# A change to a kernel

A Trainium2 kernel in raw Bass for eight cores. Each change is traced through the code before it is run; then its result is given, and at the end why.

## The inputs

From the reference program:

~~~python
kernel_name = 'mk_seq_postln_d1_jaxref_1024_7f197d'
~~~

The reference program's inputs, by name, type and shape, before any split over the cores:

~~~text
L0_attn_x: float32 [8, 2048, 1024]
L0_attn_W_qkv: float32 [3072, 1024]
L0_attn_b_qkv: float32 [3072]
L0_attn_W_gate: float32 [1024, 1024]
L0_attn_b_gate: float32 [1024]
L0_ffn_wqkv: float32 [2, 1024, 1536]
L0_ffn_q_scale: float32 [2, 64]
L0_ffn_k_scale: float32 [2, 64]
L0_ffn_wo: float32 [2, 512, 1024]
L0_ffn_ln_g: float32 [2, 1024]
L0_ffn_ln_b: float32 [2, 1024]
L0_ffn_w1: float32 [2, 1024, 5460]
L0_ffn_b1: float32 [2, 5460]
L0_ffn_w2: float32 [2, 2730, 1024]
L0_ffn_b2: float32 [2, 1024]
~~~

## The kernel

This version passes the check below. Parts that the changes do not touch are left out, as marked.

~~~python
import numpy as np
import ml_dtypes
from contextlib import ExitStack
import concourse.bass as bass
import concourse.mybir as mybir
from concourse.alu_op_type import AluOpType as OP
from concourse.bass_utils import run_bass_kernel_spmd
F32 = mybir.dt.float32
BF16 = mybir.dt.bfloat16
FP16 = mybir.dt.float16
AX = mybir.AxisListType
AF = mybir.ActivationFunctionType
BB = ml_dtypes.bfloat16
T, D, DJ = 2048, 1024, 8
NB, BT = 4, 512
XW = 16 + BT
HEADS, DH, INNER = 8, 64, 512
WIN = 512
HID = 2730
NPC = 22
TAIL = HID - 21 * 128
QK_SCALE = 8.0
NSTEP = 8
NSLOT = 5
NLOAD = 19
C_K, C_V, C_G, C_Q = 0, 8, 16, 24
C_L, C_LW = 32, 70
O_B1A, O_B1G, O_B2, O_LG, O_LB, O_KS, O_QS = 0, 22, 44, 52, 60, 68, 69
N_VEC = C_L + 2 * C_LW
SEM_NAMES = (
    "const_in", "x_in0", "x_in1", "x_in2", "x_in3", "wqkv_in", "wo_in", "tab_in",
    "slot_in0", "slot_in1", "slot_in2", "slot_in3", "slot_in4", "prep",
    "filled",
    "k_sb", "kv", "cum", "carry", "t1", "g_lin", "g_exp", "g_ln", "gate", "gated", "s_sum",
    "l_sq", "l_m2", "l_var", "l_ln", "l_rs", "l_mr", "l_mul", "l_ap", "hn", "halo",
    "x1_st0", "x1_st1", "x1_st2", "x1_st3",
    "z_sq", "ss_ln", "rn", "zn", "rot_a", "rot_b", "roped", "v_sb",
    "s_min", "p_exp", "den", "p_norm", "pt_in0", "pt_in1", "o_sb", "x2",
    "gelu", "hg", "x3",
    "x1_ld", "y_add", "out_st0", "out_st1", "out_st2", "out_st3",
) + tuple(f"wa_in{m}" for m in range(8))
def weave(main, side, lo=0.0, hi=1.0):
    out, n, k = [], len(main), 0
    for i, p in enumerate(main):
        out.append(p)
        f = ((i + 1) / n - lo) / (hi - lo)
        upto = len(side) if i == n - 1 else max(0, min(len(side), int(round(f * len(side)))))
        out += side[k:upto]
        k = max(k, upto)
    return out
def a0_pieces(b):
    return [("a0", b, m, x) for m in range(DJ) for x in "KVGQ"]
def ln_stats(kind, i):
    return [("lst", kind, i, j) for j in range(DJ)] + [("lch", kind, i)]
def qkv_pieces(n):
    out = []
    for c in range(DJ + 3):
        if c < DJ:
            out.append(("qk", n, c))
        if 1 <= c <= DJ:
            out.append(("ss", n, c - 1))
        if c >= 3:
            out.append(("ro", n, c - 3))
        if 2 <= c <= DJ + 1:
            out.append(("zn", n, c - 2))
        if c % 2 == 1 and c < DJ:
            out.append(("v", n, c // 2))
    return out
def attn_pieces(n):
    out = []
    for u in range(16 + 3):
        if u < 16:
            out.append(("sc", n, u))
        if 1 <= u <= 16:
            out.append(("nm", n, u - 1))
        if u >= 3:
            out.append(("av", n, u - 3))
            if (u - 3) % 4 == 3:
                out.append(("ot", n, (u - 3) // 4))
    return out
def w1_pieces(n):
    return [("w1", n, c, x) for c in range(NPC - 1) for x in "ga"] + [("w1", n, NPC - 1, "t")]
def w2_pieces(n):
    return [("w2", n, dc, h) for dc in range(DJ) for h in range(2)]
def build_order():
    o = []
    lap = [[("lap", b, jp) for jp in range(4)] for b in range(NB)]
    wo = [[("wo", n, m) for m in range(DJ)] for n in range(NSTEP)]
    hn = [[("hn", n, h) for h in range(2)] for n in range(NSTEP)]
    o += a0_pieces(0) + ln_stats("A", 0)
    o += weave(a0_pieces(1), lap[0] + qkv_pieces(0)) + ln_stats("A", 1)
    o += weave(a0_pieces(2), lap[1] + attn_pieces(0) + wo[0] + qkv_pieces(1)) + ln_stats("A", 2)
    o += weave(a0_pieces(3), lap[2] + attn_pieces(1)) + ln_stats("A", 3)
    o += lap[3] + ln_stats("F", 0) + hn[0]
    for n in range(NSTEP):
        l, b = n // NB, n % NB
        side = [("hal", n)]
        if n + 1 < NSTEP:
            side += wo[n + 1]
        if l == 1 and b > 0:
            side += fin_pieces(b - 1)
        o += weave(w1_pieces(n), side, 0.0, 0.5)
        if n + 1 < NSTEP:
            o += ln_stats("F", n + 1)
        if n + 2 < NSTEP:
            q = qkv_pieces(n + 2)
            o += q[:3] + [hn[n + 1][0]] + q[3:8] + [hn[n + 1][1]] + q[8:]
            o += weave(w2_pieces(n), attn_pieces(n + 2))
        else:
            o += weave(w2_pieces(n), hn[n + 1] if n + 1 < NSTEP else [])
    o += fin_pieces(NB - 1)
    return o
def fin_pieces(b):
    return [("yadd", b, h) for h in range(2)] + ln_stats("Y", b) + [("yap", b, j) for j in range(DJ)]
class Prog:
    def __init__(self, nc):
        self.nc = nc
        self.st = ExitStack()
        self.order = build_order()
        self._number()
        self._declare_dram()
        self._alloc()
        self.S = {n: self.st.enter_context(nc.semaphore(n)) for n in SEM_NAMES}
    def _number(self):
        self.F, self.RB, self.SQ = {}, {}, {}
        self.LQ, self.LAP, self.HC, self.NAP = {}, {}, {}, {}
        filled = ring = sq = lq = ap = halo = 0
        for p in self.order:
            k = p[0]
            if k in ("a0", "v", "wo", "w1") or (k == "w2" and p[3] == 0):
                self.RB[p[:3] if k == "w2" else p] = ring % 3
                ring += 1
            if k in ("a0", "lst", "qk", "ss", "zn", "v", "sc", "av", "wo", "w1") \
                    or (k == "w2" and p[3] == 1):
                filled += 1
                self.F[p] = filled
            if k in ("lst", "qk"):
                self.SQ[p] = sq % 4
                sq += 1
            if k == "lch":
                self.LQ[p[1:]] = lq
                self.LAP[p[1:]] = ap
                lq += 1
            if k in ("lap", "hn", "yap"):
                ap += 1
                self.NAP[p] = ap
            if k == "lap" and p[2] == 3 and p[1] < NB - 1:
                halo += 1
                self.HC["x1", p[1] + 1] = halo
            if k == "hal":
                n, b = p[1], p[1] % NB
                if b < NB - 1:
                    halo += 1
                    self.HC["x2", n + 1] = halo
                if 1 <= n < NB:
                    halo += 1
                    self.HC["x3", n] = halo
        for p in self.order:
            if p[0] == "lst":
                self.LQ[p[1:3]] = self.LQ[p[1], p[2]]
    def _declare_dram(self):
        nc = self.nc
        def inp(name, shape, dt=F32):
            return nc.dram_tensor(name, shape, dt, kind="ExternalInput").ap()
        self.dx = inp("xT", [NB, 128, DJ * BT])
        self.dwa = inp("wa", [8, 128, 4096])
        self.dwqkv = inp("wqkv_i", [2, 128, 12288])
        self.dwo = inp("wo_i", [2, 128, 4096])
        self.dw1 = inp("w1_i", [2, 11, 128, 4096])
        self.dw2 = inp("w2_i", [2, DJ, 128, NPC * 128])
        self.dvec = inp("vecs", [128, N_VEC])
        self.dtab = inp("rope", [NB, 128, 4 * BT], FP16)
        self.dmask = inp("mask", [128, 256], BF16)
        self.deye = inp("eye", [128, 128], BF16)
        self.dones = inp("onem", [128, 128], BF16)
        self.dbd = inp("bd", [128, 128], BF16)
        self.dsw = inp("sw", [128, 128], FP16)
        self.dout = nc.dram_tensor("outT", [D, T], F32, kind="ExternalOutput").ap()
        self.dx1 = nc.dram_tensor("x1h", [NB, 128, DJ * BT], BF16, kind="Internal").ap()
    def sb(self, name, cols, dtype=BF16):
        return self.st.enter_context(self.nc.sbuf_tensor(name, [128, cols], dtype))
    def _alloc(self):
        self.XT = self.sb("XT", DJ * NB * XW)
# ... lines 184 to 191 left out
        self.SQB = self.sb("SQB", 4 * BT)
# ... lines 193 to 196 left out
        self.P = self.sb("P", 2 * 1280)
        self.PT = self.sb("PT", 2 * 1280)
# ... lines 199 to 221 left out
        self.ONEM = self.sb("ONEM", 128)
        self.BD = self.sb("BD", 128)
        self.EYE = self.sb("EYE", 128)
        self.SW = self.sb("SW", 128, FP16)
        ps = self.st.enter_context(self.nc.psum_tensor("pR", [128, 3 * 512], F32))
        self.pS = self.st.enter_context(self.nc.psum_tensor("pS", [128, 2048], F32))
        self.pO = self.st.enter_context(self.nc.psum_tensor("pO", [128, 512], F32))
        self.ring = [ps[:, 512 * k:512 * (k + 1)] for k in range(3)]
        self.XTv = self.XT[:].rearrange("p (j b n) -> p j b n", j=DJ, b=NB)
    def x(self, j, b, shift=0):
        o = (j * NB + b) * XW + 16 - shift
        return self.XT[:, o:o + BT]
    def xs(self, j, b):
        return self.x(j, b, 1 if j >= 4 else 0)
    def xj(self, j0, j1, b, shift=0):
        return self.XTv[:, j0:j1, b, 16 - shift:XW - shift]
    def slot(self, i):
        return self.WA[:, 4096 * (i % NSLOT):4096 * (i % NSLOT + 1)]
    def hg(self, c):
        o = 4096 * NSLOT + 512 * c
        return self.WA[:, o:o + 512]
    def sbank(self, k):
        return self.pS[:, 512 * k:512 * (k + 1)]
    def vec(self, l, o):
        c = C_L + C_LW * l + o
        return self.VEC[:, c:c + 1]
    def kt(self, g, slot, lo, hi):
        o = (g * 2 + slot) * BT
        return self.KT[:, o + lo:o + hi]
    def lsrc(self, kind, i, j):
        if kind == "A":
            return self.SB[:, BT * j:BT * (j + 1)]
        if kind == "F":
            return self.xs(j, i % NB)
        return self.x(j, i)
    @staticmethod
    def window(n, t):
        return (4 - t if n % NB else 0), t + 1
    def pe(self, e):
        S, F = self.S, self.F
        free = [None, None, None]
        n_sc = n_zn = n_ss = n_ro = n_ln = n_ot = 0
        e.wait_ge(S["const_in"], 96)
        for p in self.order:
            k = p[0]
            if p in self.RB:
                r = self.RB[p]
                if free[r]:
                    e.wait_ge(S[free[r][0]], free[r][1])
                bank = self.ring[r]
            if k == "a0":
                _, b, m, x = p
                i = 8 * b + m
                if m == 0 and x == "K":
                    e.wait_ge(S[f"x_in{b}"], 16)
                if b == 0 and x == "K":
                    e.wait_ge(S[f"wa_in{m}"], 16)
                w0 = 4096 * m + 1024 * "KVGQ".index(x)
                for j in range(DJ):
                    ins = e.matmul(bank, self.WA[:, w0 + 128 * j:w0 + 128 * (j + 1)], self.x(j, b),
                                   start=(j == 0), stop=(j == DJ - 1))
                ins.then_inc(S["filled"], 1)
                free[r] = ({"K": "k_sb", "V": "kv", "G": "g_lin", "Q": "t1"}[x], i + 1)
            elif k == "lst":
                _, kind, i, j = p
                q = self.LQ[kind, i]
                if j == 0:
                    if n_sc:
                        e.wait_ge(S["p_exp"], 2 * n_sc)
                    if n_zn:
                        e.wait_ge(S["zn"], n_zn)
                        e.wait_ge(S["ss_ln"], n_ss)
                    if q:
                        e.wait_ge(S["l_mr"], q)
                e.wait_ge(S["l_sq"], 8 * q + j + 1)
                sq = self.SQB[:, BT * self.SQ[p]:BT * (self.SQ[p] + 1)]
                e.matmul(self.sbank(2), self.ONEM[:], self.lsrc(kind, i, j),
                         start=(j == 0), stop=(j == DJ - 1))
                e.matmul(self.sbank(3), self.ONEM[:], sq,
                         start=(j == 0), stop=(j == DJ - 1)).then_inc(S["filled"], 1)
                n_ln = q + 1
            elif k == "qk":
                _, n, c = p
                l, b = n // NB, n % NB
                if c == 0:
                    if l == 0:
                        e.wait_ge(S["l_ap"], self.NAP["lap", b, 3])
                        e.wait_ge(S["wqkv_in"], 48)
                        e.wait_ge(S["prep"], 6)
                        if b:
                            e.wait_ge(S["halo"], self.HC["x1", b])
                    else:
                        e.wait_ge(S["x3"], 8 * (b + 1))
                        e.wait_ge(S["wqkv_in"], 96)
                        if b:
                            e.wait_ge(S["halo"], self.HC["x3", b])
                    if n_sc:
                        e.wait_ge(S["p_exp"], 2 * n_sc)
                if c == 2 and n_ln:
                    e.wait_ge(S["l_mr"], n_ln)
                if c >= 3:
                    e.wait_ge(S["zn"], 8 * n + c - 2)
                elif n:
                    e.wait_ge(S["zn"], 8 * n)
                for j in range(DJ):
                    o = 1024 * c + 128 * j
                    ins = e.matmul(self.sbank(c % 3), self.WQKV[:, o:o + 128], self.xs(j, b),
                                   start=(j == 0), stop=(j == DJ - 1))
                ins.then_inc(S["filled"], 1)
            elif k == "ss":
                _, n, c = p
# ... lines 333 to 338 left out
                q = self.SQ["qk", n, c]
                e.matmul(self.sbank(3), self.BD[:], self.SQB[:, BT * q:BT * (q + 1)],
                         start=True, stop=True).then_inc(S["filled"], 1)
                n_ss += 1
            elif k == "ro":
                n_ro += 1
            elif k == "zn":
                _, n, c = p
                e.wait_ge(S["zn"], 8 * n + c + 1)
                if n_ro:
                    e.wait_ge(S["rot_b"], n_ro)
                if c == 0 and n_ot:
                    e.wait_ge(S["o_sb"], n_ot)
                e.matmul(self.pO[:], self.SW[:], self.ZN[:],
                         start=True, stop=True).then_inc(S["filled"], 1)
                n_zn += 1
            elif k == "v":
                _, n, t = p
                b = n % NB
                for j in range(DJ):
                    ins = e.matmul(bank, self.xs(j, b)[:, 128 * t:128 * (t + 1)],
                                   self.WQKV[:, 8192 + 512 * j:8192 + 512 * (j + 1)],
                                   start=(j == 0), stop=(j == DJ - 1))
                ins.then_inc(S["filled"], 1)
                free[r] = ("v_sb", 4 * n + t + 1)
            elif k == "sc":
# ... lines 365 to 368 left out
                if u == 0:
                    e.wait_ge(S["zn"], 8 * n + 8)
                    e.wait_ge(S["ss_ln"], 8 * n + 8)
                if n_ln:
                    e.wait_ge(S["l_mr"], n_ln)
                if n_sc:
                    e.wait_ge(S["p_exp"], 2 * n_sc)
                before, own = self.window(n, t)
                last = before + own - 1
# ... lines 378 to 388 left out
                for i, (kslot, lo, hi, o) in enumerate(parts):
                    ends = i == len(parts) - 1 or parts[i + 1][3] // 512 > o // 512
                    for hd in range(2):
                        h = slice(64 * hd, 64 * hd + 64)
                        ins = e.matmul(self.pS[:, 1024 * hd + o:1024 * hd + o + hi - lo],
                                       self.QT[h, BT * g + 128 * t:BT * g + 128 * (t + 1)],
                                       self.kt(g, kslot, lo, hi)[h, :], start=False, stop=ends)
                ins.then_inc(S["filled"], 1)
                n_sc += 1
            elif k == "av":
                _, n, u = p
                g, t = u // 4, u % 4
                U = 16 * n + u
                e.wait_ge(S["v_sb"], 4 * n + t + 1)
                if t == 0:
                    if n_ot:
                        e.wait_ge(S["o_sb"], n_ot)
                    e.wait_ge(S["rot_b"], n_ro)
                e.wait_ge(S[f"pt_in{U % 2}"], 16 * (U // 2 + 1))
                before, own = self.window(n, t)
                nch = before + own
                for kc in range(nch):
                    vt = 4 * (1 - n % 2) + t + kc if kc < before else 4 * (n % 2) + kc - before
                    for hd in range(2):
                        o = 1280 * (U % 2) + 128 * (nch * hd + kc)
                        ins = e.matmul(self.pO[64 * hd:64 * hd + 64, 128 * t:128 * (t + 1)],
                                       self.V[:, BT * vt + 64 * (2 * g + hd):
                                              BT * vt + 64 * (2 * g + hd + 1)],
                                       self.PT[:, o:o + 128], start=(kc == 0), stop=(kc == nch - 1))
                ins.then_inc(S["filled"], 1)
            elif k == "ot":
                n_ot += 1
            elif k == "wo":
                _, n, m = p
                if m == 0:
                    e.wait_ge(S["o_sb"], 4 * n + 4)
                    e.wait_ge(S["wo_in"], 16 * (n // NB + 1))
                for g in range(4):
                    ins = e.matmul(bank, self.WO[:, 1024 * g + 128 * m:1024 * g + 128 * (m + 1)],
                                   self.OT[:, BT * g:BT * (g + 1)], start=(g == 0), stop=(g == 3))
                ins.then_inc(S["filled"], 1)
                free[r] = ("x2", 8 * n + m + 1)
            elif k == "w1":
# ... lines 432 to 437 left out
                for j in range(DJ):
                    if c == 0 and x == "g":
                        e.wait_ge(S["hn"], 8 * n + j + 1)
                    ins = e.matmul(bank[0:wd, :],
                                   self.slot(i)[:, w0 + 128 * j:w0 + 128 * j + wd],
                                   self.HN[:, BT * j:BT * (j + 1)],
                                   start=(j == 0), stop=(j == DJ - 1))
                ins.then_inc(S["filled"], 1)
                free[r] = ("gelu" if x == "g" else "hg", NPC * n + c + 1)
            elif k == "w2":
                _, n, dc, h = p
                i = NLOAD * n + 11 + dc
                r = self.RB[p[:3]]
                bank = self.ring[r]
                if h == 0:
                    if free[r]:
                        e.wait_ge(S[free[r][0]], free[r][1])
                    e.wait_ge(S[f"slot_in{i % NSLOT}"], 16 * (i // NSLOT + 1))
                for pc in range(11 * h, 11 * h + 11):
                    if dc == 0:
                        e.wait_ge(S["hg"], NPC * n + pc + 1)
                    kk = 128 if pc < NPC - 1 else TAIL
                    ins = e.matmul(bank, self.slot(i)[0:kk, 128 * pc:128 * (pc + 1)],
                                   self.hg(pc)[0:kk, :], start=(pc == 0), stop=(pc == NPC - 1))
                if h == 1:
                    ins.then_inc(S["filled"], 1)
                    free[r] = ("x3", 8 * n + dc + 1)
    def act(self, e):
        S, F = self.S, self.F
        sq_user = [0, 0, 0, 0]
        e.wait_ge(S["const_in"], 96)
        e.wait_ge(S["prep"], 6)
        for p in self.order:
# ... lines 471 to 488 left out
                e.wait_ge(S["g_exp"], i + 1)
                e.activation(self.E, self.E, AF.Ln, bias=self.CST[:, 1:2]).then_inc(S["g_ln"], 1)
                e.wait_ge(S["g_ln"], i + 1)
                if i:
                    e.wait_ge(S["gated"], i)
                e.activation(self.GS, self.E, AF.Exp, scale=-1.0).then_inc(S["gate"], 1)
            elif k == "lst":
                _, kind, i, j = p
                q = self.LQ[kind, i]
                if kind == "A":
                    e.wait_ge(S["s_sum"], 8 * i + j + 1)
                elif kind == "F":
                    e.wait_ge(S["x2"], 8 * i + j + 1)
                    if j == 4 and i % NB:
                        e.wait_ge(S["halo"], self.HC["x2", i])
                else:
                    e.wait_ge(S["y_add"], 2 * i + j // 4 + 1)
                s = self.SQ[p]
                if sq_user[s]:
                    e.wait_ge(S["filled"], sq_user[s])
                e.activation(self.SQB[:, BT * s:BT * (s + 1)], self.lsrc(kind, i, j),
                             AF.Square).then_inc(S["l_sq"], 1)
                sq_user[s] = F[p]
            elif k == "lch":
                _, kind, i = p
                q = self.LQ[kind, i]
                e.wait_ge(S["filled"], F["lst", kind, i, DJ - 1])
                if q:
                    e.wait_ge(S["l_rs"], q)
                e.activation(self.V1[:], self.sbank(2), AF.Square).then_inc(S["l_m2"], 1)
                e.wait_ge(S["l_var"], q + 1)
                e.activation(self.V1[:], self.V1[:], AF.Ln).then_inc(S["l_ln"], 1)
                e.wait_ge(S["l_ln"], q + 1)
                if self.LAP[kind, i]:
                    e.wait_ge(S["l_ap"], self.LAP[kind, i])
                e.activation(self.RH[:] if kind == "F" else self.R[:], self.V1[:], AF.Exp,
                             scale=-0.5).then_inc(S["l_rs"], 1)
            elif k == "qk":
# ... lines 527 to 529 left out
                if sq_user[s]:
                    e.wait_ge(S["filled"], sq_user[s])
                e.activation(self.SQB[:, BT * s:BT * (s + 1)], self.sbank(c % 3),
                             AF.Square).then_inc(S["z_sq"], 1)
                sq_user[s] = F["ss", n, c]
            elif k == "ss":
# ... lines 536 to 539 left out
                if m >= 2:
                    e.wait_ge(S["zn"], m - 1)
                e.activation(rn, self.sbank(3), AF.Ln, bias=self.CST[:, 2:3]).then_inc(S["ss_ln"], 1)
                e.wait_ge(S["ss_ln"], m + 1)
                e.activation(rn, rn, AF.Exp, scale=-0.5).then_inc(S["rn"], 1)
            elif k == "v":
# ... lines 546 to 548 left out
                e.copy(self.V[:, BT * vt:BT * (vt + 1)],
                       self.ring[self.RB[p]]).then_inc(S["v_sb"], 1)
            elif k == "sc":
                _, n, u = p
                U = 16 * n + u
                w = 128 * sum(self.window(n, u % 4))
                for hd in range(2):
                    cc = 2 * (U % 2) + hd
                    e.wait_ge(S["s_min"], 2 * U + hd + 1)
                    if hd == 0 and U >= 2:
                        e.wait_ge(S[f"pt_in{U % 2}"], 16 * (U // 2))
                    e.activation(self.P[:, 1280 * (U % 2) + w * hd:1280 * (U % 2) + w * (hd + 1)],
                                 self.pS[:, 1024 * hd:1024 * hd + w], AF.Exp,
                                 bias=self.NM[:, cc:cc + 1], scale=-1.0,
                                 accum_out=self.DEN[:, cc:cc + 1]).then_inc(S["p_exp"], 1)
            elif k == "ot":
                _, n, g = p
                e.wait_ge(S["filled"], F["av", n, 4 * g + 3])
                e.copy(self.OT[:, BT * g:BT * (g + 1)], self.pO[:]).then_inc(S["o_sb"], 1)
            elif k == "w1" and p[3] != "a":
                _, n, c, x = p
                m = NPC * n + c
# ... lines 571 to 580 left out
    def dve(self, e):
        S, F = self.S, self.F
        halo = 0
# ... lines 584 to 594 left out
        for p in self.order:
# ... lines 596 to 670 left out
            elif k == "hn":
# ... lines 672 to 680 left out
                if h and b:
                    e.wait_ge(S["halo"], self.HC["x2", n])
                e.tensor_tensor(half, self.xj(4 * h, 4 * h + 4, b, h),
                                self.RH[:].unsqueeze(1).broadcast_to((128, 4, BT)),
# ... lines 685 to 690 left out
                for j in range(4 * h, 4 * h + 4):
                    hj = self.HN[:, BT * j:BT * (j + 1)]
                    e.tensor_scalar(hj, hj, self.vec(l, O_LG + j), self.vec(l, O_LB + j),
                                    op0=OP.mult, op1=OP.add).then_inc(S["hn"], 1)
            elif k == "zn":
                _, n, c = p
# ... lines 697 to 701 left out
                e.scalar_tensor_tensor(self.ZN[:], self.sbank(c % 3), scale,
                                       self.RN[:, BT * (c % 2):BT * (c % 2 + 1)],
                                       op0=OP.mult, op1=OP.mult).then_inc(S["zn"], 1)
                e.wait_ge(S["zn"], m + 1)
                if c == 0:
                    e.wait_ge(S["tab_in"], 16 * (n + 1))
                o = BT * (2 if c % 2 == 0 else 0)
                e.tensor_tensor(self.RA[:], self.ZN[:], self.TAB[:, o:o + BT],
                                op=OP.mult).then_inc(S["rot_a"], 1)
            elif k == "ro":
                _, n, c = p
                m = 8 * n + c
                g = c // 2
                o = BT * (3 if c % 2 == 0 else 1)
                e.wait_ge(S["filled"], F["zn", n, c])
                if m:
                    e.wait_ge(S["roped"], m)
                e.tensor_tensor(self.RBT[:], self.pO[:], self.TAB[:, o:o + BT],
                                op=OP.mult).then_inc(S["rot_b"], 1)
                e.wait_ge(S["rot_a"], m + 1)
                e.wait_ge(S["rot_b"], m + 1)
                dst = self.kt(g, n % 2, 0, BT) if c % 2 == 0 else self.QT[:, BT * g:BT * (g + 1)]
                e.tensor_tensor(dst, self.RA[:], self.RBT[:], op=OP.add).then_inc(S["roped"], 1)
            elif k == "sc":
                _, n, u = p
                U = 16 * n + u
                w = 128 * sum(self.window(n, u % 4))
                for hd in range(2):
# ... lines 730 to 732 left out
                    if hd == 0 and U >= 2:
                        e.wait_ge(S["p_exp"], 2 * U - 2)
                    e.tensor_reduce(self.NM[:, cc:cc + 1], self.pS[:, 1024 * hd:1024 * hd + w],
                                    axis=AX.X, op=OP.min).then_inc(S["s_min"], 1)
            elif k == "nm":
                _, n, u = p
                U = 16 * n + u
                w = 128 * sum(self.window(n, u % 4))
                e.wait_ge(S["p_exp"], 2 * U + 2)
                if U:
                    e.wait_ge(S["p_norm"], 2 * U)
                e.reciprocal(self.RC[:], self.DEN[:, 2 * (U % 2):2 * (U % 2) + 2]
                             ).then_inc(S["den"], 1)
                e.wait_ge(S["den"], U + 1)
                for hd in range(2):
                    o = 1280 * (U % 2) + w * hd
                    e.tensor_scalar(self.P[:, o:o + w], self.P[:, o:o + w], self.RC[:, hd:hd + 1],
                                    None, op0=OP.mult).then_inc(S["p_norm"], 1)
            elif k == "wo":
                _, n, m = p
                l, b = n // NB, n % NB
                e.wait_ge(S["filled"], F[p])
                if m == 0:
                    if l == 0:
                        e.wait_ge(S["l_ap"], self.NAP["lap", b, 3])
                        e.wait_ge(S[f"x1_st{b}"], 16)
                        if b < NB - 1:
                            e.wait_ge(S["halo"], self.HC["x1", b + 1])
                    else:
                        e.wait_ge(S["x3"], 8 * (b + 1))
                        if b < NB - 1:
                            e.wait_ge(S["halo"], self.HC["x3", b + 1])
                e.tensor_tensor(self.x(m, b), self.ring[self.RB[p]], self.x(m, b),
                                op=OP.add).then_inc(S["x2"], 1)
            elif k == "hal":
                _, n = p
                b = n % NB
                e.wait_ge(S["halo"], halo)
                if b < NB - 1:
                    e.wait_ge(S["filled"], max(F["qk", n + 1, 7], F["v", n + 1, 3]))
                    e.wait_ge(S["x2"], 8 * n + 8)
                    e.tensor_copy(self.XTv[:, 4:8, b + 1, 15:16],
                                  self.XTv[:, 4:8, b, XW - 1:XW]).then_inc(S["halo"], 1)
                    halo += 1
                if 1 <= n < NB:
                    e.wait_ge(S["l_ap"], self.NAP["hn", n, 1])
                    e.wait_ge(S["x3"], 8 * n)
                    e.tensor_copy(self.XTv[:, 4:8, n, 15:16],
                                  self.XTv[:, 4:8, n - 1, XW - 1:XW]).then_inc(S["halo"], 1)
                    halo += 1
            elif k == "w1" and p[3] != "g":
# ... lines 784 to 787 left out
                e.wait_ge(S["filled"], F[p])
                e.wait_ge(S["gelu"], m + 1)
                e.scalar_tensor_tensor(self.hg(c)[0:wd, :], self.ring[self.RB[p]][0:wd, :],
                                       self.vec(n // NB, O_B1A + c)[0:wd, :],
                                       self.GT[0:wd, g0:g0 + BT],
                                       op0=OP.add, op1=OP.mult).then_inc(S["hg"], 1)
            elif k == "w2" and p[3] == 1:
                _, n, dc, _ = p
                b = n % NB
                e.wait_ge(S["filled"], F[p])
                if dc == 0:
                    e.wait_ge(S["x2"], 8 * n + 8)
                    if b < NB - 1:
                        e.wait_ge(S["halo"], self.HC["x2", n + 1])
                xt = self.x(dc, b)
                e.scalar_tensor_tensor(xt, self.ring[self.RB[p[:3]]], self.vec(n // NB, O_B2 + dc), xt,
# ... lines 804 to 826 left out
    def pool(self, e):
        S, F = self.S, self.F
        def x_load(b):
            e.dma_start(out=self.xj(0, DJ, b),
                        in_=self.dx[b].rearrange("p (j n) -> p j n", j=DJ)).then_inc(S[f"x_in{b}"], 16)
        def wqkv_load(l):
            for c in range(3):
                e.dma_start(out=self.WQKV[:, 4096 * c:4096 * (c + 1)],
                            in_=self.dwqkv[l][:, 4096 * c:4096 * (c + 1)]).then_inc(S["wqkv_in"], 16)
        def slot_load(i):
            n, q = i // NLOAD, i % NLOAD
            l, sem = n // NB, S[f"slot_in{i % NSLOT}"]
            if q < 11:
                w = 4096 if q < 10 else 3072
                e.dma_start(out=self.slot(i)[:, 0:w], in_=self.dw1[l, q][:, 0:w]).then_inc(sem, 16)
            else:
                e.dma_start(out=self.slot(i)[:, 0:128 * NPC],
                            in_=self.dw2[l, q - 11]).then_inc(sem, 16)
# ... lines 845 to 853 left out
        for p in self.order:
# ... lines 855 to 857 left out
                slot_load(p[2])
            elif k == "w1" and ((p[2] % 2 == 1 and p[3] == "a") or p[3] == "t"):
                e.wait_ge(S["filled"], F[p])
                i = NLOAD * p[1] + p[2] // 2 + NSLOT
                if i < NLOAD * NSTEP:
                    slot_load(i)
            elif k == "w2" and p[3] == 1:
                if p[1] == 2 and p[2] == 0:
                    e.wait_ge(S["filled"], F["wo", 3, 7])
                    e.dma_start(out=self.WO[:], in_=self.dwo[1]).then_inc(S["wo_in"], 16)
                e.wait_ge(S["filled"], F[p])
                i = NLOAD * p[1] + 11 + p[2] + NSLOT
                if i < NLOAD * NSTEP:
                    slot_load(i)
            elif k == "sc" and p[1] == 3 and p[2] == 0:
                e.wait_ge(S["filled"], max(F["qk", 3, 7], F["v", 3, 3]))
                wqkv_load(1)
    def sp(self, e):
        S = self.S
        def x1_load(b):
            e.dma_start(out=self.SB[:], in_=self.dx1[b]).then_inc(S["x1_ld"], 16)
        e.dma_start(out=self.VEC[:], in_=self.dvec).then_inc(S["const_in"], 16)
        e.dma_start(out=self.ONEM[:], in_=self.dones).then_inc(S["const_in"], 16)
        e.dma_start(out=self.BD[:], in_=self.dbd).then_inc(S["const_in"], 16)
        e.dma_start(out=self.EYE[:], in_=self.deye).then_inc(S["const_in"], 16)
        e.dma_start(out=self.SW[:], in_=self.dsw).then_inc(S["const_in"], 16)
        e.dma_start(out=self.MASK[:], in_=self.dmask).then_inc(S["const_in"], 16)
        e.dma_start(out=self.TAB[:], in_=self.dtab[0]).then_inc(S["tab_in"], 16)
        for p in self.order:
# ... lines 887 to 890 left out
                e.dma_start(out=self.dx1[b].rearrange("p (j n) -> p j n", j=DJ),
                            in_=self.xj(0, DJ, b)).then_inc(S[f"x1_st{b}"], 16)
            elif k == "ro" and p[2] == 7 and p[1] + 1 < NSTEP:
                n = p[1] + 1
                e.wait_ge(S["roped"], 8 * n)
                e.dma_start(out=self.TAB[:], in_=self.dtab[n % NB]).then_inc(S["tab_in"], 16)
            elif k == "nm":
                _, n, u = p
                U = 16 * n + u
                w = 128 * sum(self.window(n, u % 4))
                e.wait_ge(S["p_norm"], 2 * U + 2)
                if U >= 2:
                    ahead = ("av", n, u - 2) if u >= 2 else ("av", n - 1, u + 14)
                    e.wait_ge(S["filled"], self.F[ahead])
                o = 1280 * (U % 2)
                e.dma_start_transpose(
                    out=self.PT[:, o:o + 2 * w].rearrange("p (c q) -> p c q", q=128),
                    in_=self.P[:, o:o + 2 * w]).then_inc(S[f"pt_in{U % 2}"], 16)
            elif k == "w2" and p[1] >= NB and p[2] == 0 and p[3] == 0:
                b = p[1] - NB
                e.wait_ge(S[f"x1_st{b}"], 16)
                if b == 0:
                    e.wait_ge(S["l_ap"], self.NAP["lap", NB - 1, 3])
                else:
                    for s in range(4):
# ... lines 916 to 926 left out
    def build(self):
        with self.nc.Block() as blk:
            blk.sync(self.sp)
            blk.gpsimd(self.pool)
            blk.tensor(self.pe)
            blk.vector(self.dve)
            blk.scalar(self.act)
        self.st.close()
# ... lines 935 to 959 left out
def build_and_run(in_maps):
    nc = bass.Bass("TRN2", target_bir_lowering=False, dynamic_dma_scratch_size=8192)
    Prog(nc).build()
    return run_bass_kernel_spmd(nc, in_maps, core_ids=list(range(len(in_maps))))
def make_in_maps(L0_attn_x, L0_attn_W_qkv, L0_attn_b_qkv, L0_attn_W_gate, L0_attn_b_gate,
# ... lines 965 to 977 left out
    wo = np.ascontiguousarray(
        np.asarray(L0_ffn_wo).reshape(2, 4, 128, D).transpose(0, 2, 1, 3).reshape(2, 128, 4096))
    w1 = np.asarray(L0_ffn_w1).reshape(2, DJ, 128, 2 * HID).transpose(0, 2, 1, 3)
# ... lines 981 to 988 left out
    w2 = np.zeros((2, NPC * 128, D), f)
# ... lines 990 to 996 left out
    for l in range(2):
# ... lines 998 to 1005 left out
        v[:, O_KS] = np.tile(np.asarray(L0_ffn_k_scale)[l], 2)
        v[:, O_QS] = np.tile(np.asarray(L0_ffn_q_scale)[l], 2)
# ... lines 1008 to 1012 left out
def kernel(**inputs):
    in_maps = make_in_maps(**inputs)
    res = build_and_run(in_maps)
    return np.stack([np.asarray(r["outT"]).T for r in res.results])
~~~

## The check

Each version is built for the chip and then run in the instruction-level simulator with its race detector on. The run must end, and the outputs must be finite and agree with the reference within bounds. A version can fail by a data race, a semaphore race, a deadlock, NaN or inf, wrong values, a read of memory that it has not written, or a refusal by the build. The simulator fills memory that was never written with NaN and refuses most reads of bytes that still belong to an earlier tile.

## Change 1, to the kernel above

~~~diff
--- before.py
+++ after.py
@@ -35,7 +35,7 @@
     "l_sq", "l_m2", "l_var", "l_ln", "l_rs", "l_mr", "l_mul", "l_ap", "hn", "halo",
     "x1_st0", "x1_st1", "x1_st2", "x1_st3",
     "z_sq", "ss_ln", "rn", "zn", "rot_a", "rot_b", "roped", "v_sb",
-    "s_min", "p_exp", "den", "p_norm", "pt_in0", "pt_in1", "o_sb", "x2",
+    "s_min", "p_exp", "den", "p_norm", "pt_a", "pt_b", "o_sb", "x2",
     "gelu", "hg", "x3",
     "x1_ld", "y_add", "out_st0", "out_st1", "out_st2", "out_st3",
 ) + tuple(f"wa_in{m}" for m in range(8))
@@ -49,39 +49,54 @@
         k = max(k, upto)
     return out
 def a0_pieces(b):
-    return [("a0", b, m, x) for m in range(DJ) for x in "KVGQ"]
+    return [("a0", b, m, x) for m in range(DJ) for x in "GKVQ"]
 def ln_stats(kind, i):
-    return [("lst", kind, i, j) for j in range(DJ)] + [("lch", kind, i)]
+    out = [("lq", kind, i, 0)]
+    for j in range(DJ):
+        if j + 1 < DJ:
+            out.append(("lq", kind, i, j + 1))
+        out.append(("lst", kind, i, j))
+    return out + [("lch", kind, i)]
 def qkv_pieces(n):
     out = []
-    for c in range(DJ + 3):
+    for c in range(DJ + 2):
+        if c >= 2:
+            out.append(("zn", n, c - 2))
         if c < DJ:
             out.append(("qk", n, c))
         if 1 <= c <= DJ:
             out.append(("ss", n, c - 1))
-        if c >= 3:
-            out.append(("ro", n, c - 3))
-        if 2 <= c <= DJ + 1:
-            out.append(("zn", n, c - 2))
         if c % 2 == 1 and c < DJ:
             out.append(("v", n, c // 2))
+        if c >= 2:
+            out += [("zs", n, c - 2), ("ro", n, c - 2)]
     return out
-def attn_pieces(n):
-    out = []
-    for u in range(16 + 3):
+def attn_pieces(n, fill=()):
+    out, k = [], 0
+    for u in range(16 + 2):
+        if 1 <= u <= 16:
+            out.append(("nm", n, u - 1))
         if u < 16:
             out.append(("sc", n, u))
+        upto = len(fill) * (2 * u + 1) // 33
+        out += fill[k:upto]
+        k = max(k, upto)
+        if u >= 2:
+            out.append(("av", n, u - 2))
+            if (u - 2) % 4 == 3:
+                out.append(("ot", n, (u - 2) // 4))
         if 1 <= u <= 16:
-            out.append(("nm", n, u - 1))
-        if u >= 3:
-            out.append(("av", n, u - 3))
-            if (u - 3) % 4 == 3:
-                out.append(("ot", n, (u - 3) // 4))
+            out.append(("tp", n, u - 1, 0))
+        upto = len(fill) * (2 * u + 2) // 33
+        out += fill[k:upto]
+        k = max(k, upto)
+        if 1 <= u <= 16:
+            out.append(("tp", n, u - 1, 1))
     return out
 def w1_pieces(n):
     return [("w1", n, c, x) for c in range(NPC - 1) for x in "ga"] + [("w1", n, NPC - 1, "t")]
 def w2_pieces(n):
-    return [("w2", n, dc, h) for dc in range(DJ) for h in range(2)]
+    return [("w2", n, dc, h) for dc in range(DJ) for h in range(4)]
 def build_order():
     o = []
     lap = [[("lap", b, jp) for jp in range(4)] for b in range(NB)]
@@ -90,7 +105,7 @@
     o += a0_pieces(0) + ln_stats("A", 0)
     o += weave(a0_pieces(1), lap[0] + qkv_pieces(0)) + ln_stats("A", 1)
     o += weave(a0_pieces(2), lap[1] + attn_pieces(0) + wo[0] + qkv_pieces(1)) + ln_stats("A", 2)
-    o += weave(a0_pieces(3), lap[2] + attn_pieces(1)) + ln_stats("A", 3)
+    o += lap[2] + attn_pieces(1, a0_pieces(3)) + ln_stats("A", 3)
     o += lap[3] + ln_stats("F", 0) + hn[0]
     for n in range(NSTEP):
         l, b = n // NB, n % NB
@@ -100,14 +115,17 @@
         if l == 1 and b > 0:
             side += fin_pieces(b - 1)
         o += weave(w1_pieces(n), side, 0.0, 0.5)
+        w2 = w2_pieces(n)
         if n + 1 < NSTEP:
-            o += ln_stats("F", n + 1)
+            o += w2[:2] + ln_stats("F", n + 1)
+            w2 = w2[2:]
         if n + 2 < NSTEP:
             q = qkv_pieces(n + 2)
-            o += q[:3] + [hn[n + 1][0]] + q[3:8] + [hn[n + 1][1]] + q[8:]
-            o += weave(w2_pieces(n), attn_pieces(n + 2))
+            q = q[:3] + [hn[n + 1][0]] + q[3:12] + [hn[n + 1][1]] + q[12:]
+            o += weave(q, w2[:8])
+            o += attn_pieces(n + 2, w2[8:])
         else:
-            o += weave(w2_pieces(n), hn[n + 1] if n + 1 < NSTEP else [])
+            o += weave(w2, hn[n + 1] if n + 1 < NSTEP else [])
     o += fin_pieces(NB - 1)
     return o
 def fin_pieces(b):
@@ -124,17 +142,25 @@
     def _number(self):
         self.F, self.RB, self.SQ = {}, {}, {}
         self.LQ, self.LAP, self.HC, self.NAP = {}, {}, {}, {}
-        filled = ring = sq = lq = ap = halo = 0
+        filled = sq = lq = ap = halo = 0
+        banks = [0, 1, 2]
         for p in self.order:
             k = p[0]
-            if k in ("a0", "v", "wo", "w1") or (k == "w2" and p[3] == 0):
-                self.RB[p[:3] if k == "w2" else p] = ring % 3
-                ring += 1
-            if k in ("a0", "lst", "qk", "ss", "zn", "v", "sc", "av", "wo", "w1") \
-                    or (k == "w2" and p[3] == 1):
+            if k in ("a0", "v", "wo", "w1", "tp") or (k == "w2" and p[3] == 0):
+                if k == "tp":
+                    r = 2
+                elif k == "w1" or (k == "wo" and p[1]):
+                    r = banks[0]
+                else:
+                    r = next(x for x in banks if x != 2)
+                banks.remove(r)
+                banks.append(r)
+                self.RB[p[:3] if k == "w2" else p] = r
+            if k in ("a0", "lst", "qk", "ss", "zs", "v", "sc", "tp", "av", "wo", "w1") \
+                    or (k == "w2" and p[3] == 3):
                 filled += 1
                 self.F[p] = filled
-            if k in ("lst", "qk"):
+            if k in ("lq", "qk"):
                 self.SQ[p] = sq % 4
                 sq += 1
             if k == "lch":
@@ -156,7 +182,7 @@
                     halo += 1
                     self.HC["x3", n] = halo
         for p in self.order:
-            if p[0] == "lst":
+            if p[0] in ("lq", "lst"):
                 self.LQ[p[1:3]] = self.LQ[p[1], p[2]]
     def _declare_dram(self):
         nc = self.nc
@@ -227,6 +253,7 @@
         self.pS = self.st.enter_context(self.nc.psum_tensor("pS", [128, 2048], F32))
         self.pO = self.st.enter_context(self.nc.psum_tensor("pO", [128, 512], F32))
         self.ring = [ps[:, 512 * k:512 * (k + 1)] for k in range(3)]
+        self.pT = ps[:, 1024:1536].bitcast(BF16)
         self.XTv = self.XT[:].rearrange("p (j b n) -> p j b n", j=DJ, b=NB)
     def x(self, j, b, shift=0):
         o = (j * NB + b) * XW + 16 - shift
@@ -294,10 +321,10 @@
                     if q:
                         e.wait_ge(S["l_mr"], q)
                 e.wait_ge(S["l_sq"], 8 * q + j + 1)
-                sq = self.SQB[:, BT * self.SQ[p]:BT * (self.SQ[p] + 1)]
+                sq = self.SQ["lq", kind, i, j]
                 e.matmul(self.sbank(2), self.ONEM[:], self.lsrc(kind, i, j),
                          start=(j == 0), stop=(j == DJ - 1))
-                e.matmul(self.sbank(3), self.ONEM[:], sq,
+                e.matmul(self.sbank(3), self.ONEM[:], self.SQB[:, BT * sq:BT * (sq + 1)],
                          start=(j == 0), stop=(j == DJ - 1)).then_inc(S["filled"], 1)
                 n_ln = q + 1
             elif k == "qk":
@@ -342,7 +369,7 @@
                 n_ss += 1
             elif k == "ro":
                 n_ro += 1
-            elif k == "zn":
+            elif k == "zs":
                 _, n, c = p
                 e.wait_ge(S["zn"], 8 * n + c + 1)
                 if n_ro:
@@ -395,16 +422,29 @@
                                        self.kt(g, kslot, lo, hi)[h, :], start=False, stop=ends)
                 ins.then_inc(S["filled"], 1)
                 n_sc += 1
+            elif k == "tp":
+                _, n, u, hd = p
+                U = 16 * n + u
+                w = 128 * sum(self.window(n, u % 4))
+                e.wait_ge(S["p_norm"], 2 * U + hd + 1)
+                for c in range(w // 128):
+                    o = 1280 * (U % 2) + w * hd + 128 * c
+                    ins = e.transpose(self.pT[:, 128 * c:128 * (c + 1)], self.P[:, o:o + 128],
+                                      self.EYE[:])
+                ins.then_inc(S["filled"], 1)
+                free[2] = ("pt_b" if hd else "pt_a", U + 1)
             elif k == "av":
                 _, n, u = p
                 g, t = u // 4, u % 4
                 U = 16 * n + u
-                e.wait_ge(S["v_sb"], 4 * n + t + 1)
+                if u < 4:
+                    e.wait_ge(S["v_sb"], 4 * n + t + 1)
                 if t == 0:
                     if n_ot:
                         e.wait_ge(S["o_sb"], n_ot)
                     e.wait_ge(S["rot_b"], n_ro)
-                e.wait_ge(S[f"pt_in{U % 2}"], 16 * (U // 2 + 1))
+                e.wait_ge(S["pt_a"], U + 1)
+                e.wait_ge(S["pt_b"], U + 1)
                 before, own = self.window(n, t)
                 nch = before + own
                 for kc in range(nch):
@@ -453,13 +493,13 @@
                     if free[r]:
                         e.wait_ge(S[free[r][0]], free[r][1])
                     e.wait_ge(S[f"slot_in{i % NSLOT}"], 16 * (i // NSLOT + 1))
-                for pc in range(11 * h, 11 * h + 11):
+                for pc in range((0, 6, 11, 17)[h], (6, 11, 17, 22)[h]):
                     if dc == 0:
                         e.wait_ge(S["hg"], NPC * n + pc + 1)
                     kk = 128 if pc < NPC - 1 else TAIL
                     ins = e.matmul(bank, self.slot(i)[0:kk, 128 * pc:128 * (pc + 1)],
                                    self.hg(pc)[0:kk, :], start=(pc == 0), stop=(pc == NPC - 1))
-                if h == 1:
+                if h == 3:
                     ins.then_inc(S["filled"], 1)
                     free[r] = ("x3", 8 * n + dc + 1)
     def act(self, e):
@@ -492,7 +532,7 @@
                 if i:
                     e.wait_ge(S["gated"], i)
                 e.activation(self.GS, self.E, AF.Exp, scale=-1.0).then_inc(S["gate"], 1)
-            elif k == "lst":
+            elif k == "lq":
                 _, kind, i, j = p
                 q = self.LQ[kind, i]
                 if kind == "A":
@@ -508,7 +548,7 @@
                     e.wait_ge(S["filled"], sq_user[s])
                 e.activation(self.SQB[:, BT * s:BT * (s + 1)], self.lsrc(kind, i, j),
                              AF.Square).then_inc(S["l_sq"], 1)
-                sq_user[s] = F[p]
+                sq_user[s] = F["lst", kind, i, j]
             elif k == "lch":
                 _, kind, i = p
                 q = self.LQ[kind, i]
@@ -556,11 +596,18 @@
                     cc = 2 * (U % 2) + hd
                     e.wait_ge(S["s_min"], 2 * U + hd + 1)
                     if hd == 0 and U >= 2:
-                        e.wait_ge(S[f"pt_in{U % 2}"], 16 * (U // 2))
+                        e.wait_ge(S["filled"], F["tp", n, u - 2, 1] if u >= 2 else F["tp", n - 1, u + 14, 1])
                     e.activation(self.P[:, 1280 * (U % 2) + w * hd:1280 * (U % 2) + w * (hd + 1)],
                                  self.pS[:, 1024 * hd:1024 * hd + w], AF.Exp,
                                  bias=self.NM[:, cc:cc + 1], scale=-1.0,
                                  accum_out=self.DEN[:, cc:cc + 1]).then_inc(S["p_exp"], 1)
+            elif k == "tp" and p[3] == 1:
+                _, n, u, _ = p
+                U = 16 * n + u
+                w = 128 * sum(self.window(n, u % 4))
+                o = 1280 * (U % 2) + w
+                e.wait_ge(S["filled"], F[p])
+                e.copy(self.PT[:, o:o + w], self.pT[:, 0:w]).then_inc(S["pt_b"], 1)
             elif k == "ot":
                 _, n, g = p
                 e.wait_ge(S["filled"], F["av", n, 4 * g + 3])
@@ -713,7 +760,7 @@
                 m = 8 * n + c
                 g = c // 2
                 o = BT * (3 if c % 2 == 0 else 1)
-                e.wait_ge(S["filled"], F["zn", n, c])
+                e.wait_ge(S["filled"], F["zs", n, c])
                 if m:
                     e.wait_ge(S["roped"], m)
                 e.tensor_tensor(self.RBT[:], self.pO[:], self.TAB[:, o:o + BT],
@@ -748,6 +795,13 @@
                     o = 1280 * (U % 2) + w * hd
                     e.tensor_scalar(self.P[:, o:o + w], self.P[:, o:o + w], self.RC[:, hd:hd + 1],
                                     None, op0=OP.mult).then_inc(S["p_norm"], 1)
+            elif k == "tp" and p[3] == 0:
+                _, n, u, _ = p
+                U = 16 * n + u
+                w = 128 * sum(self.window(n, u % 4))
+                o = 1280 * (U % 2)
+                e.wait_ge(S["filled"], F[p])
+                e.tensor_copy(self.PT[:, o:o + w], self.pT[:, 0:w]).then_inc(S["pt_a"], 1)
             elif k == "wo":
                 _, n, m = p
                 l, b = n // NB, n % NB
@@ -791,7 +845,7 @@
                                        self.vec(n // NB, O_B1A + c)[0:wd, :],
                                        self.GT[0:wd, g0:g0 + BT],
                                        op0=OP.add, op1=OP.mult).then_inc(S["hg"], 1)
-            elif k == "w2" and p[3] == 1:
+            elif k == "w2" and p[3] == 3:
                 _, n, dc, _ = p
                 b = n % NB
                 e.wait_ge(S["filled"], F[p])
@@ -861,7 +915,7 @@
                 i = NLOAD * p[1] + p[2] // 2 + NSLOT
                 if i < NLOAD * NSTEP:
                     slot_load(i)
-            elif k == "w2" and p[3] == 1:
+            elif k == "w2" and p[3] == 3:
                 if p[1] == 2 and p[2] == 0:
                     e.wait_ge(S["filled"], F["wo", 3, 7])
                     e.dma_start(out=self.WO[:], in_=self.dwo[1]).then_inc(S["wo_in"], 16)
@@ -894,18 +948,6 @@
                 n = p[1] + 1
                 e.wait_ge(S["roped"], 8 * n)
                 e.dma_start(out=self.TAB[:], in_=self.dtab[n % NB]).then_inc(S["tab_in"], 16)
-            elif k == "nm":
-                _, n, u = p
-                U = 16 * n + u
-                w = 128 * sum(self.window(n, u % 4))
-                e.wait_ge(S["p_norm"], 2 * U + 2)
-                if U >= 2:
-                    ahead = ("av", n, u - 2) if u >= 2 else ("av", n - 1, u + 14)
-                    e.wait_ge(S["filled"], self.F[ahead])
-                o = 1280 * (U % 2)
-                e.dma_start_transpose(
-                    out=self.PT[:, o:o + 2 * w].rearrange("p (c q) -> p c q", q=128),
-                    in_=self.P[:, o:o + 2 * w]).then_inc(S[f"pt_in{U % 2}"], 16)
             elif k == "w2" and p[1] >= NB and p[2] == 0 and p[3] == 0:
                 b = p[1] - NB
                 e.wait_ge(S[f"x1_st{b}"], 16)
~~~

### Trace

1. The diff, hunk by hunk.
 - `SEM_NAMES`: `pt_in0/1` become `pt_a`, `pt_b`.
 - `a0_pieces`: the order within one m goes from "KVGQ" to "GKVQ".
 - `ln_stats`: a new `lq` piece (ACT square) runs one ahead of `lst`.
 - `qkv_pieces`: `zn` (DVE) moves before `qk`; a new `zs` piece carries the PE swap matmul into `pO`.
 - `attn_pieces`: `nm` first, `av` lag of 2, new `tp` pieces, a `fill` list.
 - `w2_pieces`: four quarters; `build_order` is rewoven.
 - `_number`: ring banks picked by least recent use, with bank 2 for `tp`; F keys `zs`, `tp`, `w2` h=3; SQ keys `lq`.
 - `pT`: bf16 view of ring bank 2.
 - PE: `lst`, `zs`, `tp`, `av`, `w2`. ACT: `lq`, exp wait, `tp` copy for head 1. DVE: `ro`, `tp` copy for head 0, `w2` h=3. Pool: `w2` h=3. SP: the transposing DMA is removed.

2. Semaphore names. `pt_a` is raised only by DVE (`.then_inc(S["pt_a"], 1)`) and `pt_b` only by ACT, once per U each. `av` waits for U+1 on both. The old `pt_in` readers printed (exp on ACT, `av` on PE, SP) are all replaced. This closes.

3. The bank picker and the four-quarter `w2`. Question: can a `v` take the bank of a half-finished `w2`? With two banks other than 2, one `v` between h=0 and h=3 takes the other bank; two would take the open one. `q` has 44 pieces plus 2 `hn`, so 46. The side list is dc0 h2,h3, dc1 h0..h3, dc2 h0,h1. `weave` emits the k-th after main piece 3, 9, 15, 21, 26, 32, 38, 44. The `v` pieces are main pieces 5, 15, 26, 37. The open interval of dc0 contains v0 only; dc1 (after 15 to after 32) contains v2 only; v3 at 37 precedes dc2's h0. From there `attn_pieces` adds only `tp`, which takes bank 2. No open bank is overwritten.

4. `tp` on PE. U=0: head 0 waits `p_norm` 1, writes up to 640 bf16 (1280 bytes) of the 2 KiB bank, and sets `free[2]=("pt_a",1)`. Head 1 waits that and sets `("pt_b",1)`. U=1 head 0 waits `pt_b` 1. So PE, DVE and ACT take turns in bank 2. A later `w1` on bank 2 waits the same `free[2]`. Output dtype equals input dtype, as the Trainium skill requires of a transpose, and VectorE and ScalarE may read bf16 in PSUM. The blocks are disjoint 128-column ranges.

5. P and PT reuse. Exp at U=2 waits `F["tp",n,0,1]`, after both transposes of U=0, which themselves waited `p_norm`; P and DEN are free. The PT copy for U=2 waits `F["tp",n,2,0]`; `av` of U=0 is emitted in iteration 2, and `tp` of U=2 in iteration 3, so its increment comes later on PE. The Trainium skill states that matmuls complete in program order. The removed SP wait on `av` is thereby covered. At a step boundary the key `n - 1, u + 14` gives pieces 14 and 15, which exist.

6. Deadlock over the attention order. Iteration u on DVE: `nm` u-1, mins of u, copy of u-1. ACT: exp u, copy of head 1 of u-1. PE: `sc` u, `av` u-2, `tp` u-1. Exp u needs mins of u and `tp` u-2, both from earlier places; no circle appears. At u=17 only `nm`-free trailing work remains.

7. `zn`/`zs`. `zn` c overwrites ZN; DVE has by then run `ro` c-1, which waits `F["zs",n,c-1]`. `zs` c waits `rot_b` n_ro with n_ro = 8n+c, the preceding reader of `pO`. `qk` c waits `zn` 8n+c-2, the reader of bank c%3. The rest of the DVE `zn` waits is left out.

8. `lq`/`lst`. `l_sq` rises once per `lq`, and PE `lst` j waits 8q+j+1. The slot's `sq_user` is F of `lst` j, four squares earlier, ahead in order. This holds.

9. The a0 order. The PE branch is fully printed and no hunk touches it: `if m == 0 and x == "K": e.wait_ge(S[f"x_in{b}"], 16)` and `if b == 0 and x == "K": e.wait_ge(S[f"wa_in{m}"], 16)`. Earlier K came first in each m, so V, G and Q followed those waits. Now `("a0", 0, 0, "G")` is the first piece of `self.order`.

10. First trip by hand. PE waits `const_in` 96: six constant DMAs on SP. Then the piece is G, b=0, m=0. It is in RB with bank 0 and `free[0]` is None, so no wait. Neither `x == "K"` test holds. `w0 = 4096*0 + 1024*2 = 2048`; the matmuls read `WA[:, 2048:3072]` and `x(j, 0)` for j 0..7. The bytes of `x(j,0)` are written by `x_load(0)`, whose completion increments `x_in0`, and the WA block's load is the one announced on `wa_in0`. PE has waited on neither.

11. Does `const_in` cover them? It counts only the SP constants (VEC, ONEM, BD, EYE, SW, MASK). `x_load` is issued from the Pool queue. The Trainium skill says that the ordering available for a DMA's bytes is its own completion semaphore, and that nothing else orders DMAs across engines. The left-out Pool lines can set when the loads are issued, but cannot make PE wait: PE's code shows no such wait before G.

12. Further trips. For m=1, b=0, G reads `WA[:, 6144:7168]` before `wa_in1` is waited by K of m=1. For b=1, m=0, G reads `x(j,1)` before `x_in1`. So the same hole recurs for eight weight blocks and for inputs 0, 1 and 2.

13. Weighing. The attention and ring rewrites trace clean in the printed lines. The a0 reorder leaves the very first matmuls reading WA and XT with nothing ordering them against the DMAs that fill them; it is unordered on every schedule. With the race detector on, the unordered DMA write against the matmul read should be the first report. If the read came before any byte landed, NaN or an unwritten read is the alternative face of the same fault. The forecast is a data race at the first G matmul.

Verdict before the run: it fails with a data race (chance of passing: 4 in 100).

### Result

The version failed with a data race.

~~~text
RaceCondition: Single-core race (core 0)
READ(XT) without proper synchronization with prior op WRITE(XT) that updates x_in0 to 16, but this READ only waited on x_in0 >= 0. The prior op is SDMA packets on SWDGE queue 0 (qPoolDynamic) engines 0,1,2,3,4,5,6,7,8,9,10,11,12,13,14,15 (#0 on engine 0).
Prior Instruction I-167 :  PL DMACopy out=[dt.bfloat16@XT_set+16:[[16896, 128], [2112, 8], [1, 512]]] in=[dt.float32@xT_set:[[512, 1024], [1, 1], [1, 512]]] queue=qPoolDynamic mode=Copy oob_is_err=True cce_op=AluOpType.bypass single_packet=False ant_dge_precooked=False  update:S[x_in0]+=16
Current Instruction I-501 :  PE Matmult out=[dt.float32@pR_set:[[1536, 128], [1, 512]]] in=[dt.bfloat16@XT_set+16:[[16896, 128], [1, 512]], dt.bfloat16@WA_set+2048:[[32768, 128], [1, 128]]] start_tensor_calc=True stop_tensor_calc=False tile_size=(128, 128) tile_position=(0, 0) 
~~~

## Trying a fix

Steps 9 to 12 found it: I-501 is G's first matmul (`WA_set+2048`, `XT_set+16`), unordered against I-167, whose `x_in0` reaches 16. `x_in{b}` and `wa_in{m}` are still awaited at K, now second; both waits belong at G. No other printed line has this slip.

~~~diff
--- before.py
+++ after.py
@@ -300,7 +300,7 @@
                 _, b, m, x = p
                 i = 8 * b + m
-                if m == 0 and x == "K":
+                if m == 0 and x == "G":
                     e.wait_ge(S[f"x_in{b}"], 16)
-                if b == 0 and x == "K":
+                if b == 0 and x == "G":
                     e.wait_ge(S[f"wa_in{m}"], 16)
                 w0 = 4096 * m + 1024 * "KVGQ".index(x)
~~~

G opens every m, so PE waits for each input block and each weight block before its first read, and K, V and Q follow in queue order. No count changes, and the loads do not seem to need an earlier G, so no circle is expected. The risk is a second fault behind the first one: the left-out `a0` branches of ACT and DVE may rely on K coming first, and the rewoven attention has not yet run. Chance of passing: 82 in 100.

The patched version passed the check.

The run shows that the check passes with both waits at G; the patched version was not run on a chip. The patch cures the fault: the same two waits now stand before the first reader, nothing is added, and the order "GKVQ" is kept. The run did not test the `wa_in{m}` half alone. The forecast's risk about the ACT and DVE `a0` branches was a guess at left-out lines, and the run reported nothing there.

## Why change 1 failed

What a DMA wrote is known to have landed once its own completion semaphore has its full count, and here PE had waited only on `const_in`, which counts other DMAs. PE could therefore read stale or partly loaded data on a chip too. Before the change K came first in each m, so its waits also covered V, G and Q, which follow it in PE's program order.

The trace in hindsight. Steps 9 to 11 decided it and hold: the untouched `x == "K"` tests, the first G piece, and `const_in` not covering the Pool load. The bank-interval count of step 3 (46 pieces, `v` at 5, 15, 26, 37) holds too. One slip decides nothing: step 2 lists SP among the `pt_in` readers, but SP's transposing DMA raised that count and was removed.

The patched version keeps the attention, bank and `lq` rewrites of steps 2 to 8, and the check finds no fault in them. Step 12's weight blocks and inputs 1 and 2 were not run as separate failures, and lines left out of ACT and DVE might order the later inputs indirectly. The repair covers all of them. Step 7 left the unseen DVE `zn` waits open; the passing run reports nothing there.

To carry over. When pieces that share a load are reordered, check that a wait conditioned on one piece's name still comes before the first read of the load in the engine's new order.
